# A change to a kernel

A Trainium2 kernel in Tile. Each change is traced through the code before it is run; then its result is given, and at the end why.

## The inputs

From the reference program:

~~~python
kernel_name = 'mk_flamingo_gated_d2_seqx_r4_b9f3e1'
~~~

The reference program's inputs, by name, type and shape:

~~~text
x: float32 [32, 112, 256]
ctx_512: float32 [32, 375, 128]
g_xattn: float32 [2]
g_ffn: float32 [2]
L0_xattn_Wq: float32 [256, 256]
L0_xattn_bq: float32 [256]
L0_xattn_Wk: float32 [128, 256]
L0_xattn_bk: float32 [256]
L0_xattn_Wv: float32 [128, 256]
L0_xattn_bv: float32 [256]
L0_xattn_Wo: float32 [256, 256]
L0_xattn_bo: float32 [256]
L0_ffn_wf: float32 [256, 256]
L0_ffn_uf: float32 [256, 256]
L0_ffn_bf: float32 [256]
L0_ffn_wi: float32 [256, 256]
L0_ffn_ui: float32 [256, 256]
L0_ffn_bi: float32 [256]
L0_ffn_wc: float32 [256, 256]
L0_ffn_uc: float32 [256, 256]
L0_ffn_bc: float32 [256]
L0_ffn_wo: float32 [256, 256]
L0_ffn_uo: float32 [256, 256]
L0_ffn_bo: float32 [256]
L0_ffn_in_c: float32 [256]
L1_xattn_Wq: float32 [256, 1024]
L1_xattn_Wk: float32 [128, 1024]
L1_xattn_Wv: float32 [128, 1024]
L1_xattn_Wo: float32 [1024, 256]
L1_xattn_bo: float32 [256]
L1_ffn_centroids: float32 [64, 256]
L1_ffn_expert_biases: float32 [64]
L1_ffn_Ws_up: float32 [256, 128]
L1_ffn_Ws_down: float32 [128, 256]
L1_ffn_W_up: float32 [64, 256, 128]
L1_ffn_W_down: float32 [64, 128, 256]
~~~

## The kernel

This version passes the check below. Parts that the changes do not touch are left out, as marked.

~~~python
from contextlib import ExitStack
import concourse.bass as bass
import concourse.tile as tile
from concourse import mybir
from concourse._compat import with_exitstack
from concourse.masks import make_identity
F32 = mybir.dt.float32
BF16 = mybir.dt.bfloat16
I32 = mybir.dt.int32
AF = mybir.ActivationFunctionType
ALU = mybir.AluOpType
AX = mybir.AxisListType
PSUM = bass.MemoryType.PSUM
DRAM = bass.MemoryType.DRAM
B, S, D = 32, 112, 256
LKV, DC = 375, 128
NH = 16
KC, NKC = 125, 3
G = 4
NG = B // G
GT = G * S
INNER = 1024
E, F, TOPK = 64, 128, 8
NT = B * S
NBLK = 216
SBLK = 2 * E
NEARLY = 16
EARLY = 5
NSURE = 136
EW = 2 * F + D
P_SLOT, P_W, P_DST, PW = D, D + 8, D + 16, D + 24
NOWHERE = 1.0e6
EPS = 1e-5
REPLACED = -3.0e38
C_BQ, C_BK, C_BV, C_INC, C_BG = 0, 2, 4, 6, 8
R_BO0, R_BOF, R_BO1, R_EB, R_G = 0, 256, 512, 768, 832
NROW = 836
@with_exitstack
def flamingo_kernel(ctx: ExitStack, tc: tile.TileContext, a: dict, out: bass.AP):
    nc = tc.nc
    const = ctx.enter_context(tc.tile_pool(name="const", bufs=1))
    ident = const.tile([128, 128], F32, tag="ident", name="ident")
    make_identity(nc, ident)
    cols = const.tile([128, 14], F32, tag="cols", name="cols")
    nc.sync.dma_start(cols, a["cols"])
    tg = const.tile([S, 4], F32, tag="tg", name="tg")
    stats = const.tile([S, B, 2], F32, tag="stats", name="stats")
    ones = const.tile([128, 128], F32, tag="ones", name="ones")
    nc.gpsimd.memset(ones, 1.0)
    ones16 = const.tile([S, 128], BF16, tag="ones16", name="ones16")
    nc.gpsimd.memset(ones16, 1.0)
    earlier = const.tile([S, S], F32, tag="earlier", name="earlier")
    nc.gpsimd.affine_select(
        earlier, ones[:S, :S], [[1, S]], ALU.is_gt, 0.0, base=0, channel_multiplier=-1
    )
    earlier16 = const.tile([S, S], BF16, tag="earlier16", name="earlier16")
    nc.vector.tensor_copy(earlier16, earlier)
    count = const.tile([128, NBLK + 2], I32, tag="count", name="count")
    nc.gpsimd.iota(count, [[128, NBLK + 2]], base=0, channel_multiplier=0)
    steps = const.tile([128, NBLK + 2], F32, tag="steps", name="steps")
    nc.vector.tensor_copy(steps, count)
    e_row32 = const.tile([128, E], I32, tag="e_row32", name="e_row32")
    nc.gpsimd.iota(e_row32, [[NT, E]], base=0, channel_multiplier=0)
    e_row128 = const.tile([128, E], F32, tag="e_row128", name="e_row128")
    e_row = const.tile([S, E], F32, tag="e_row", name="e_row")
    nc.vector.tensor_copy(e_row128, e_row32)
    nc.vector.tensor_scalar(e_row, e_row128[:S], 1.0, None, ALU.add)
    e_col32 = const.tile([128, 1], I32, tag="e_col32", name="e_col32")
    nc.gpsimd.iota(e_col32, [[0, 1]], base=0, channel_multiplier=1)
    e_col = const.tile([128, 1], F32, tag="e_col", name="e_col")
    nc.vector.tensor_copy(e_col, e_col32)
    planned32 = const.tile([B, 1], I32, tag="planned32", name="planned32")
    nc.gpsimd.iota(planned32, [[0, 1]], base=2 * (EARLY - 5), channel_multiplier=8)
    planned = const.tile([B, 1], F32, tag="planned", name="planned")
    nc.vector.tensor_copy(planned, planned32)
    place32 = const.tile([S, TOPK], I32, tag="place32", name="place32")
    nc.gpsimd.iota(place32, [[1, TOPK]], base=0, channel_multiplier=TOPK)
    place = const.tile([S, TOPK], F32, tag="place", name="place")
    nc.vector.tensor_copy(place, place32)
    seen = const.tile([S, G, E], BF16, tag="seen", name="seen")
    nc.vector.memset(seen[:, 0, :], 0.0)
    counts = const.tile([E, B], F32, tag="counts", name="counts")
    half = const.tile([S, G], F32, tag="half", name="half")
    nc.gpsimd.memset(half, -0.5)
    cent = const.tile([128, 2, E], F32, tag="cent", name="cent")
    nc.sync.dma_start(cent, a["centT"].rearrange("(c p) e -> p c e", p=128))
    dram = ctx.enter_context(tc.tile_pool(name="dram", bufs=1, space=DRAM))
    xrows = dram.tile([E * NT, PW], F32, tag="xrows", name="xrows")
    yrows = dram.tile([NT * TOPK, D], F32, tag="yrows", name="yrows")
    def disjoint(group, ins):
        tc.declare_no_dep(ins.ins, group=group, reason="other rows")
        tc.add_to_no_dep_group(group, ins.ins)
    xs = [const.tile([S, G, D], F32, tag=f"x{g}", name=f"x{g}") for g in range(NG)]
    small = ctx.enter_context(tc.tile_pool(name="small", bufs=4))
    routes = ExitStack()
    rtp = routes.enter_context(tc.tile_pool(name="route", bufs=1, side="right"))
    su = rtp.tile([128, 2, F], F32, tag="su", name="su")
    nc.gpsimd.dma_start(su, a["ws_up"].rearrange("(c p) f -> p c f", p=128))
    sdn = rtp.tile([F, D], F32, tag="sdn", name="sdn")
    nc.gpsimd.dma_start(sdn, a["ws_down"])
    attention = ExitStack()
    rows = attention.enter_context(tc.tile_pool(name="rows", bufs=1)).tile(
        [S, NROW], F32, tag="rows", name="rows"
    )
    nc.sync.dma_start(rows, a["rows"].partition_broadcast(S))
    nc.scalar.activation(tg, rows[:, R_G : R_G + 4], AF.Tanh)
    work = attention.enter_context(tc.tile_pool(name="work", bufs=2))
    def row_stats(b):
        st = small.tile([S, 6], F32, tag="bn", name=f"bn_{b}")
        nc.vector.bn_stats(st, xs[b // G][:, b % G, :])
        nc.vector.bn_aggr(stats[:, b, :], st)
    def inverse_std(rstd, g):
        of = rstd[:, g * G : g * G + G]
        nc.gpsimd.tensor_scalar(of, stats[:, g * G : g * G + G, 1], EPS, None, ALU.add)
        nc.gpsimd.tensor_tensor(of, of, half, ALU.pow)
    def normed_T(g, rstd, dst, psum, tag, pool=None, ptag="mm"):
        xn = (pool or work).tile([S, G, D], F32, tag="xn", name=f"xn_{tag}_{g}")
        for j in range(G):
            b = g * G + j
            nc.vector.tensor_scalar(
                xn[:, j, :], xs[g][:, j, :], stats[:, b, 0:1], rstd[:, b : b + 1],
                ALU.subtract, ALU.mult,
            )
        for c in range(2):
            pt = psum.tile([128, GT], F32, tag=ptag, name=f"ptx_{tag}_{g}_{c}")
# ... lines 126 to 130 left out
    def gated(b, branch, gate):
        xb = xs[b // G][:, b % G, :]
        nc.vector.scalar_tensor_tensor(xb, branch, tg[:, gate : gate + 1], xb, ALU.mult, ALU.add)
    def output_rows(pools, tag, b, oT, w, nchunk, bias, gate):
        po = pools["ps_m"].tile([S, D], F32, tag="mm", name=f"po_{tag}_{b}")
        for c in range(nchunk):
            nc.tensor.matmul(
                po, oT[:, c, :], w[:, c, :], start=(c == 0), stop=(c == nchunk - 1)
            )
        t = work.tile([S, D], F32, tag="t", name=f"to_{tag}_{b}")
        nc.vector.tensor_tensor(t, po, rows[:, bias : bias + D], ALU.add)
        gated(b, t, gate)
        row_stats(b)
    def route(b, pool, psum):
        xb = xs[b // G][:, b % G, :]
        late = b >= B - 2
        side = nc.vector if late else nc.gpsimd
        before, after = seen[:, b % G, :], seen[:, (b + 1) % G, :]
        rs = small.tile([S, 1], F32, tag="rs", name=f"rs_{b}")
        nc.gpsimd.tensor_scalar(rs, stats[:, b, 1:2], EPS, None, ALU.add)
        nc.gpsimd.tensor_tensor(rs, rs, half[:, :1], ALU.pow)
        row = pool.tile([S, PW], F32, tag="row", name=f"row_{b}", bufs=3)
        side.tensor_scalar(
            row[:, :D], xb, stats[:, b, 0:1], rs, ALU.subtract, ALU.mult
        )
        nc.gpsimd.tensor_scalar(
            row[:, P_DST : P_DST + TOPK], place, float(b * S * TOPK), None, ALU.add
        )
        yield
        yield
        yield
        xT = pool.tile([128, 2, S], F32, tag="xTr", name=f"xTr_{b}")
        pt = psum.tile([128, 2, S], F32, tag="mm", name=f"ptr_{b}")
# ... lines 164 to 168 left out
        pu = psum.tile([128, S + E], F32, tag="mm", name=f"pu_{b}")
        u, aff = pu[:, :S], pu[:S, S:]
        for k in range(2):
            nc.tensor.matmul(aff, xT[:, k, :], cent[:, k, :], start=(k == 0), stop=(k == 1))
        for k in range(2):
            nc.tensor.matmul(u, su[:, k, :], xT[:, k, :], start=(k == 0), stop=(k == 1))
        def mat(name, dtype=F32, cols=E):
            return pool.tile([S, cols], dtype, tag=name, name=f"{name}_{b}")
# ... lines 177 to 180 left out
        hs = pool.tile([F, S], F32, tag="hs", name=f"hs_{b}")
        nc.scalar.activation(hs, u, AF.Tanh, scale=0.5)
        nc.vector.tensor_tensor(biased, aff, rows[:, R_EB : R_EB + E], ALU.add)
        nc.vector.scalar_tensor_tensor(hs, hs, 1.0, u, ALU.add, ALU.mult)
        yield
        top = mat("top", cols=TOPK)
        nc.vector.max(top, biased)
        nc.vector.match_replace(rest, top, biased, REPLACED)
        nc.vector.tensor_tensor(chosen, rest, biased, ALU.not_equal)
        side.tensor_scalar(w, w, 1.0, None, ALU.add)
        side.tensor_tensor(after, before, chosen, ALU.add)
        yield
        po = psum.tile([S, D + E + 1], F32, tag="mm", name=f"pos_{b}")
        pr = po[:, D : D + E]
        nc.tensor.matmul(pr, earlier16, chosen, start=True, stop=False)
        nc.tensor.matmul(pr, ones16[:, :S], before, start=False, stop=True)
        nc.tensor.matmul(po[:, :D], hs, sdn, start=True, stop=True)
        if b > 0:
            pn = po[:E, D + E :]
            nc.tensor.matmul(pn, before, ones16[:, 0:1], start=True, stop=True)
            nc.vector.tensor_copy(counts[:, b - 1 : b], pn)
        nc.vector.reciprocal(w, w)
        side.tensor_tensor(w, w, chosen, ALU.mult)
        nc.vector.tensor_tensor(slot, pr, e_row, ALU.add)
        side.tensor_tensor(slot, slot, chosen, ALU.mult)
        yield
        nc.vector.scalar_tensor_tensor(xb, po[:, :D], tg[:, 3:4], xb, ALU.mult, ALU.add)
        tot = mat("wtot", cols=1)
        nc.vector.tensor_reduce(tot, w, AX.X, ALU.add)
        nc.vector.tensor_scalar(tot, tot, 1e-8, 2.0, ALU.add, ALU.mult)
        nc.vector.reciprocal(tot, tot)
        slots = mat("slots", cols=TOPK)
        at = pool.tile([S, TOPK], I32, tag="at", name=f"at_{b}", bufs=3)
        nc.vector.max(slots, slot)
        nc.vector.tensor_scalar(row[:, P_SLOT : P_SLOT + TOPK], slots, -1.0, None, ALU.add)
        side.tensor_scalar(w, w, tot, None, ALU.mult)
        yield
        pick = mat("pick", cols=TOPK * E)
        pick = pick.rearrange("p (k e) -> p k e", e=E)
        nc.vector.tensor_tensor(
            pick, slot.unsqueeze(1).to_broadcast([S, TOPK, E]),
            slots.unsqueeze(2).to_broadcast([S, TOPK, E]), ALU.is_equal,
        )
        side.tensor_tensor(
            pick, pick, w.unsqueeze(1).to_broadcast([S, TOPK, E]), ALU.mult
        )
        yield
        nc.vector.tensor_reduce(row[:, P_W : P_W + TOPK], pick, AX.X, ALU.add)
        for k in range(TOPK):
            nc.vector.tensor_scalar(
# ... lines 231 to 240 left out
    with ExitStack() as att:
        cpool = att.enter_context(tc.tile_pool(name="ctxT", bufs=1))
        cts = [cpool.tile([DC, G, LKV], F32, tag=f"c{g}", name=f"c{g}") for g in range(NG)]
        rstd_r, rstd_1 = (
            cpool.tile([S, B], F32, tag=f"rstd{i}", name=f"rstd_{i}") for i in range(2)
        )
        recurrence = ExitStack()
        wrp = recurrence.enter_context(tc.tile_pool(name="wr", bufs=1, side="right"))
        wg = wrp.tile([128, 2, 3 * D], F32, tag="wg", name="wg")
        ug = wrp.tile([128, 2, 3 * D], F32, tag="ug", name="ug")
        wot = wrp.tile([128, 2, D], F32, tag="wot", name="wot")
        uot = wrp.tile([128, 2, D], F32, tag="uot", name="uot")
        with ExitStack() as ph:
            wp = ph.enter_context(tc.tile_pool(name="w0", bufs=1))
            wq = wp.tile([128, 2, D], F32, tag="wq", name="wq0")
            wk = wp.tile([DC, D], F32, tag="wk", name="wk0")
            wv = wp.tile([DC, 2 * D], F32, tag="wv", name="wv0")
            wo = wp.tile([128, 2, D], F32, tag="wo", name="wo0")
# ... lines 259 to 264 left out
            one = wp.tile([128, 1], F32, tag="one", name="one0")
# ... lines 266 to 268 left out
            bq4 = wp.tile([128, 2], F32, tag="bq4", name="bq4")
            nc.vector.tensor_scalar(bq4, cols[:, C_BQ : C_BQ + 2], 0.25, None, ALU.mult)
            kTs, qps = [], []
            for i in range(6):
                kT = wp.tile([128, LKV], F32, tag=f"kT{i}", name=f"kT0_{i}")
                nc.vector.tensor_copy(kT, one.to_broadcast([128, LKV]))
                kTs.append(kT)
            for i in range(2):
                qp = wp.tile([128, 4, GT], F32, tag=f"qp{i}", name=f"qp0_{i}")
# ... lines 278 to 280 left out
            for i in range(2):
                v = wp.tile([KC, NKC, NH, 32], F32, tag=f"v{i}", name=f"v0_{i}")
# ... lines 283 to 286 left out
            for i in range(3):
                nm = wp.tile([S, 4, 32], F32, tag=f"nm{i}", name=f"nm0_{i}")
                nc.gpsimd.memset(nm, 0.0)
                nms.append(nm)
            pp = ph.enter_context(tc.tile_pool(name="p0", bufs=2))
            kvp = ph.enter_context(tc.tile_pool(name="kv0", bufs=2))
            ps_s = ph.enter_context(tc.tile_pool(name="ps_s0", bufs=5, space=PSUM))
            ps_m = ph.enter_context(tc.tile_pool(name="ps_m0", bufs=3, space=PSUM))
# ... lines 295 to 300 left out
            def inputs(n):
                b, g = n // 4, n % 4
                if n == 1:
                    nc.gpsimd.dma_start(xs[1], a["x"][G : 2 * G].rearrange("b s d -> s b d"))
                if g == 2 and b + G < B:
                    nc.gpsimd.dma_start(
                        cts[b // G + 1][:, b % G, :], a["ctxT"][:, b + G, :]
                    )
                if g == 3 and b + 2 * G < B:
                    nc.gpsimd.dma_start(xs[b // G + 2][:, b % G, :], a["x"][b + 2 * G])
                if g == 0 and 8 <= b < 24 and b % 2 == 0:
                    nc.gpsimd.dma_start(*halves[b // 2 - 4])
            bias0 = wp.tile([S, D], F32, tag="bias0", name="bias0")
            nc.gpsimd.tensor_scalar(bias0, rows[:, R_BO0 : R_BO0 + D], tg[:, 0:1], None, ALU.mult)
            rss, xns = {}, {}
            def rstd0(g):
                rs = rss[g] = small.tile([S, G], F32, tag="rs", name=f"rs0_{g}")
                nc.gpsimd.tensor_scalar(
                    rs, stats[:, g * G : g * G + G, 1], EPS, None, ALU.add
                )
                nc.gpsimd.tensor_tensor(rs, rs, half, ALU.pow)
            def normed0(g, j, engine=nc.gpsimd):
                if j == 0:
                    xns[g] = work.tile([S, G, D], F32, tag="xn", name=f"xn_a0_{g}")
                xj = xs[g][:, j, :]
                engine.tensor_scalar(
                    xns[g][:, j, :], xj, stats[:, g * G + j, 0:1], rss[g][:, j : j + 1],
                    ALU.subtract, ALU.mult,
                )
                nc.gpsimd.tensor_tensor(xj, xj, bias0, ALU.add)
            def turned0(g, c):
                if c == 0:
                    xTs[g] = kvp.tile([128, 2, GT], F32, tag="xT", name=f"xTa_{g}", bufs=1)
                pt = ps_m.tile([128, GT], F32, tag="mm", name=f"ptx_a0_{g}_{c}")
                for j in range(G):
                    nc.tensor.transpose(
                        pt[:, j * S : (j + 1) * S], xns[g][:, j, c * 128 : (c + 1) * 128],
                        ident[:S, :S],
                    )
                nc.scalar.copy(xTs[g][:, c, :], pt)
            def queries0(g, i, queue=nc.sync):
                pq = ps_m.tile([128, GT], F32, tag="mm", name=f"pq0_{g}_{i}")
# ... lines 343 to 347 left out
                q = kvp.tile([128, GT], F32, tag="q", name=f"q0_{g}_{i}")
# ... lines 349 to 354 left out
            def keys0(n):
                b, i = n // 4, n % 4 // 2
                pk = ps_m.tile([128, LKV], F32, tag="mm", name=f"pk0_{n}")
# ... lines 358 to 361 left out
                k = kvp.tile([128, LKV], F32, tag="k", name=f"k0_{n}")
# ... lines 363 to 369 left out
            def values0(b, kc):
                pv = ps_m.tile([KC, 2, NH // 2, 16], F32, tag="mm", name=f"pv0_{b}_{kc}")
                for r in range(2):
                    nc.tensor.matmul(
                        pv[:, r], cts[b // G][:, b % G, kc * KC : (kc + 1) * KC],
                        wv_of[:, r, r], start=True, stop=True,
                    )
                nc.scalar.copy(
                    vs[b % 2][:, kc, :, :16].rearrange("p (a r) j -> p r a j", r=2), pv
                )
            def quad(n, js, m, ks):
                if 0 <= n < 4 * B:
                    b, g, j0 = n // 4, n % 4, n // 4 % G * S
                    for j in js:
                        sc = ps_s.tile([S, LKV], F32, tag="s", name=f"sc0_{n}_{j}")
# ... lines 385 to 391 left out
                if 0 <= m < 4 * B:
                    if m not in pTs:
                        pTs[m] = pp.tile([KC, 4, NKC, S], F32, tag="pT", name=f"pT0_{m}")
                    st = {
                        j: ps_s.tile([KC, NKC, S], F32, tag="s", name=f"st0_{m}_{j}") for j in ks
# ... lines 397 to 406 left out
            def with_max(n):
                b, g, j0 = n // 4, n % 4, n // 4 % G * S
                pm = ps_m.tile([128, S], F32, tag="mm", name=f"pm0_{n}")
                nc.tensor.transpose(
                    pm, nms[n % 3].rearrange("p h j -> p (h j)"), ident[:S, :S]
                )
                qa = qas[n] = kvp.tile([128, S], F32, tag="qa", name=f"qa_{n}", bufs=3)
                nc.vector.tensor_tensor(
                    qa, pm, qps[b // G % 2][:, g, j0 : j0 + S], ALU.add
                )
            def values_of(n):
# ... lines 418 to 420 left out
                if g == 0:
                    outs[b] = kvp.tile([128, 4, S], F32, tag="oU", name=f"oU_{b}")
                po = ps_m.tile([128, S], F32, tag="mm", name=f"pav0_{n}")
# ... lines 424 to 430 left out
            def divided(b):
                oU = outs[b]
                pn = ps_m.tile([S, NH, 32], F32, tag="mm", name=f"pn_{b}")
                for g in range(4):
                    nc.tensor.transpose(pn[:, 4 * g : 4 * g + 4, :], oU[:, g, :], ident)
                def rest():
                    inv = small.tile([S, NH], F32, tag="inv0", name=f"inv0_{b}")
                    nc.vector.reciprocal(inv, pn[:, :, 16])
                    on = outs[b] = kvp.tile([S, NH, 16], F32, tag="on", name=f"on_{b}")
                    nc.vector.tensor_tensor(
                        on, pn[:, :, :16], inv.unsqueeze(2).to_broadcast([S, NH, 16]), ALU.mult
                    )
                return rest
            def turned_back(b):
                on = outs[b].rearrange("p h j -> p (h j)")
                pb = ps_m.tile([128, 2, S], F32, tag="mm", name=f"pb0_{b}")
                for c in range(2):
                    nc.tensor.transpose(pb[:, c, :], on[:, c * 128 : (c + 1) * 128], ident[:S, :S])
                def rest():
                    oT = outs[b] = kvp.tile([128, 2, S], F32, tag="oT", name=f"oT0_{b}")
                    nc.vector.tensor_tensor(
                        oT, pb, cols[:, C_BV : C_BV + 2].unsqueeze(2).to_broadcast([128, 2, S]),
                        ALU.add,
                    )
                return rest
            def output0(b):
                oT = outs.pop(b)
                po = ps_m.tile([S, D], F32, tag="mm", name=f"po_a0_{b}")
                for c in range(2):
                    nc.tensor.matmul(po, oT[:, c, :], wo[:, c, :], start=(c == 0), stop=(c == 1))
                xb = xs[b // G][:, b % G, :]
                return lambda: nc.vector.scalar_tensor_tensor(
                    xb, po, tg[:, 0:1], xb, ALU.mult, ALU.add
                )
# ... lines 465 to 517 left out
        w1 = att.enter_context(tc.tile_pool(name="w1", bufs=1))
        wq = w1.tile([128, 2, INNER], F32, tag="wq", name="wq1")
        wk = w1.tile([DC, INNER], F32, tag="wk", name="wk1")
        wv = w1.tile([DC, INNER], F32, tag="wv", name="wv1")
        wo = w1.tile([128, 8, D], F32, tag="wo", name="wo1")
# ... lines 523 to 526 left out
        with ExitStack() as ph:
            wp = ph.enter_context(tc.tile_pool(name="xr", bufs=1))
            rp = ph.enter_context(tc.tile_pool(name="r", bufs=2))
            blank = wp.tile([128, PW], F32, tag="blank", name="blank")
# ... lines 531 to 536 left out
            ps_g = ph.enter_context(tc.tile_pool(name="ps_g", bufs=2, space=PSUM))
            ps_m = ph.enter_context(tc.tile_pool(name="ps_mr", bufs=2, space=PSUM))
            xTs = []
            def norm_r(g):
                xT = wp.tile([128, 2, GT], F32, tag=f"xT{g}", name=f"xTr_{g}")
                normed_T(g, rstd_r, xT, ps_m, "r")
                xTs.append(xT)
            def from_x(u, m):
                t = 2 * u
                if m == 0:
                    ps[u] = [
                        ps_g.tile([128, 2, 2 * S], F32, tag=f"g{q}", name=f"pg{q}_{u}")
# ... lines 549 to 558 left out
            cT = rp.tile([128, 2, S], F32, tag="c", name="c_init")
# ... lines 560 to 565 left out
            for t in range(B):
# ... lines 567 to 570 left out
                for q in range(3):
# ... lines 572 to 578 left out
                    gt = rp.tile([128, 2, S], F32, tag=f"gate{q}", name=f"gate{q}_{t}")
# ... lines 580 to 590 left out
                cT = rp.tile([128, 2, S], F32, tag="c", name=f"c_{t}")
                nc.vector.tensor_tensor(cT, tanh_g, sig_f, ALU.add)
            pc = ps_m.tile([S, D], F32, tag="mm", name="pc")
            for k in range(2):
                nc.tensor.matmul(pc, cT[:, k, :], uot[:, k, :], start=(k == 0), stop=(k == 1))
            cterm = rp.tile([S, D], F32, tag="cterm", name="cterm", bufs=1)
            nc.vector.tensor_tensor(cterm, pc, rows[:, R_BOF : R_BOF + D], ALU.add)
            for t in range(B):
                po = ps_m.tile([S, D], F32, tag="mm", name=f"ph_{t}")
# ... lines 600 to 604 left out
                h = work.tile([S, D], F32, tag="t", name=f"h_{t}")
# ... lines 606 to 614 left out
        with ExitStack() as ph:
            pp = ph.enter_context(tc.tile_pool(name="p1", bufs=2))
            kvp = ph.enter_context(tc.tile_pool(name="kv1", bufs=2))
            ps_s = ph.enter_context(tc.tile_pool(name="ps_s1", bufs=4, space=PSUM))
            ps_m = ph.enter_context(tc.tile_pool(name="ps_m1", bufs=3, space=PSUM))
            ps_o = ph.enter_context(tc.tile_pool(name="ps_o1", bufs=1, space=PSUM))
# ... lines 621 to 624 left out
            N = 4 * B
            def normed1(g, j):
                if g >= NG:
                    return
                if j == 0:
                    xns[g] = work.tile([S, G, D], F32, tag="xn", name=f"xn_a1_{g}")
                b = g * G + j
                nc.vector.tensor_scalar(
                    xns[g][:, j, :], xs[g][:, j, :], stats[:, b, 0:1], rstd[:, b : b + 1],
                    ALU.subtract, ALU.mult,
                )
            def turned1(g, c):
                if g >= NG:
                    return
                if c == 0:
                    xTs[g] = kvp.tile([128, 2, GT], F32, tag="xT", name=f"xTb_{g}", bufs=1)
                pt = ps_m.tile([128, GT], F32, tag="mm", name=f"ptx_a1_{g}_{c}")
                for j in range(G):
                    nc.tensor.transpose(
                        pt[:, j * S : (j + 1) * S], xns[g][:, j, c * 128 : (c + 1) * 128],
                        ident[:S, :S],
                    )
                nc.vector.tensor_copy(xTs[g][:, c, :], pt)
            def queries1(h, c):
                if c == 0:
                    qTs[h] = kvp.tile([128, 8, 2 * S], F32, tag="qT", name=f"qT1_{h}")
                xT, t0 = xTs[h // 2], h % 2 * 2 * S
                pq = ps_m.tile([128, 2 * S], F32, tag="mm", name=f"pq1_{h}_{c}")
                for k in range(2):
                    nc.tensor.matmul(
                        pq, wq[:, k, c * 128 : (c + 1) * 128], xT[:, k, t0 : t0 + 2 * S],
                        start=(k == 0), stop=(k == 1),
                    )
                nc.vector.tensor_scalar(qTs[h][:, c, :], pq, 0.125, None, ALU.mult)
            def keys1(n, i):
                if n >= N:
                    return
                b, c = n // 4, n % 4 * 2 + i
                if i == 0:
                    kTs[n] = kvp.tile([128, 2, LKV], F32, tag="kT", name=f"kT1_{n}")
                pk = ps_m.tile([128, LKV], F32, tag="mm", name=f"pk1_{n}_{i}")
                nc.tensor.matmul(
                    pk, wk[:, c * 128 : (c + 1) * 128], cts[b // G][:, b % G, :],
                    start=True, stop=True,
                )
                nc.scalar.copy(kTs[n][:, i, :], pk)
            def values1(n, lo, m):
# ... lines 672 to 675 left out
                if lo == 0:
                    vs[n] = kvp.tile([KC, NKC, 256], F32, tag="v", name=f"v1_{n}", bufs=3)
                pv = ps_m.tile([KC, m, 256], F32, tag="mm", name=f"pv1_{n}_{lo}")
# ... lines 679 to 687 left out
            def scores1(n):
# ... lines 689 to 692 left out
                p = pp.tile([S, G, LKV], F32, tag="p", name=f"p_a1_{n}")
                nmax = small.tile([S, 4], F32, tag="nmax", name=f"nmax_a1_{n}")
                tot = small.tile([S, 4], F32, tag="tot", name=f"tot_a1_{n}")
                ps[n] = p, tot
                for j in range(4):
                    i, r0 = j // 2, 64 * (j % 2)
                    sc = ps_s.tile([S, LKV], F32, tag="s", name=f"ps_a1_{n}_{j}")
# ... lines 700 to 708 left out
            def normal1(n):
                if n >= N:
                    return
                p, tot = ps[n]
                inv = small.tile([S, 4], F32, tag="inv", name=f"inv_a1_{n}")
                nc.vector.reciprocal(inv, tot)
                for j in range(4):
                    nc.vector.tensor_scalar(
                        p[:, j, :], p[:, j, :], inv[:, j : j + 1], None, ALU.mult
                    )
            def turn1(n, kc):
                if not 0 <= n < N:
                    return
                if kc == 0:
                    pTs[n] = pp.tile([KC, NKC, 4 * S], F32, tag="pT", name=f"pT_a1_{n}")
                p = ps[n][0]
                pt = ps_m.tile([KC, 4 * S], F32, tag="mm", name=f"pt_a1_{n}_{kc}")
# ... lines 726 to 734 left out
            def values_of(n):
# ... lines 736 to 739 left out
                if g == 0:
                    outs[b] = kvp.tile([128, 8, S], F32, tag="oT", name=f"oT1_{b}")
                po = ps_m.tile([128, 2, S], F32, tag="mm", name=f"pav1_{n}")
# ... lines 743 to 752 left out
            def output1(n):
# ... lines 754 to 756 left out
                if g == 0:
                    pos[b] = ps_o.tile([S, D], F32, tag="o", name=f"po_a1_{b}")
# ... lines 759 to 762 left out
                if g == 3:
                    t = work.tile([S, D], F32, tag="t", name=f"to_a1_{b}")
# ... lines 765 to 815 left out
    attention.close()
    moe = ExitStack()
    wp = moe.enter_context(tc.tile_pool(name="we", bufs=1))
    wall = wp.tile([128, E * EW], F32, tag="wall", name="wall")
    w_of = wall.rearrange("p (e c) -> p e c", c=EW)
    def weights(i, eng):
        part = slice(8 * i, 8 * i + 8)
        eng.dma_start(
            w_of[:, part, : 2 * F], a["w_up"][:, part].rearrange("p e k f -> p e (k f)")
        )
        eng.dma_start(w_of[:, part, 2 * F :], a["w_down"][:, part])
    weights(0, nc.scalar)
    weights(1, nc.sync)
    ps_x = moe.enter_context(tc.tile_pool(name="ps_x", bufs=2, space=PSUM))
    ps_h = moe.enter_context(tc.tile_pool(name="ps_h", bufs=2, space=PSUM))
    ps_v = moe.enter_context(tc.tile_pool(name="ps_v", bufs=2, space=PSUM))
    ps_y = moe.enter_context(tc.tile_pool(name="ps_y", bufs=2, space=PSUM))
    w_at = wp.tile([1, NBLK], I32, tag="w_at", name="w_at")
    x_at = wp.tile([1, NBLK], I32, tag="x_at", name="x_at")
    n_blk = wp.tile([1, 2], I32, tag="n_blk", name="n_blk")
    first = wp.tile([128, SBLK + NBLK], F32, tag="first", name="first")
    nowhere = wp.tile([128, SBLK + NBLK], F32, tag="nowhere", name="nowhere")
    total = seen[:, B % G, :]
    with tc.tile_pool(name="tables", bufs=1) as ep:
        pc = ps_x.tile([E, 1], F32, tag="x", name="pc_n")
        nc.tensor.matmul(pc, total, ones16[:, 0:1], start=True, stop=True)
        nc.vector.tensor_copy(counts[:, B - 1 : B], pc)
        n_e = counts[:, B - 1 : B]
        pn = ps_x.tile([128, E], F32, tag="x", name="pn_e")
        nc.tensor.matmul(pn, ones16, total, start=True, stop=True)
        for i in range(2):
            by_two = lambda t: t[:, :SBLK].rearrange("p (e i) -> p i e", i=2)[:, i, :]
            nc.vector.tensor_scalar(by_two(nowhere), pn, 128.0 * i, e_col, ALU.subtract, ALU.is_le)
            nc.vector.tensor_scalar(by_two(first), e_row128, 128.0 * i, e_col, ALU.add, ALU.add)
        NL = NT // 128 - 2
        above = ep.tile([E, B, NL], F32, tag="above", name="above")
        nc.vector.tensor_tensor(
            above, steps[:E, 2 : 2 + NL].unsqueeze(1).to_broadcast([E, B, NL]),
            counts.unsqueeze(2).to_broadcast([E, B, NL]), ALU.is_lt,
        )
        begun = ep.tile([E, B + 1], F32, tag="begun", name="begun")
        nc.vector.memset(begun[:, 0:1], 0.0)
        nc.vector.tensor_reduce(begun[:, 1:], above, AX.X, ALU.add)
        begins = ep.tile([E, B], F32, tag="begins", name="begins")
        nc.vector.tensor_tensor(begins, begun[:, 1:], begun[:, :B], ALU.subtract)
        pb = ps_x.tile([B, 3 * E + 1], F32, tag="x", name="pb_by")
        for k, (lhs, rhs) in enumerate((
            (begins, earlier[:E, :E]), (begins, ident[:E, :E]), (begun[:, :B], ident[:E, :E]),
            (begins, ones[:E, 0:1]),
        )):
            nc.tensor.matmul(
                pb[:, k * E : k * E + (E if k < 3 else 1)], lhs, rhs, start=True, stop=True
            )
        by = ep.tile([B, 3 * E + 1], F32, tag="by", name="by")
        nc.vector.tensor_copy(by, pb)
        pf = ps_x.tile([B, 2], F32, tag="x", name="pf_span")
        nc.tensor.matmul(pf[:, 0:1], earlier[:B, :B], by[:, 3 * E :], start=True, stop=True)
        span = ep.tile([B, 2], F32, tag="span", name="span")
        nc.vector.tensor_copy(span[:, 0:1], pf[:, 0:1])
        nc.vector.tensor_tensor(span[:, 1:2], span[:, 0:1], by[:, 3 * E :], ALU.add)
        late = ep.tile([B, 1], F32, tag="late", name="late")
        nc.vector.tensor_tensor(late, span[:, 1:2], planned, ALU.is_gt)
        pt = ps_x.tile([1, 2], F32, tag="x", name="pt_blocks")
        nc.tensor.matmul(pt[:, 0:1], by[:, 3 * E :], ones[:B, 0:1], start=True, stop=True)
        nc.tensor.matmul(
            pt[:, 1:2], late[:NEARLY], ones[:NEARLY, 0:1], start=True, stop=True
        )
        nc.vector.tensor_copy(n_blk, pt)
# ... lines 884 to 887 left out
        of_b = ep.tile([B, NBLK], F32, tag="of_b", name="of_b")
        past = ep.tile([B, NBLK], F32, tag="past", name="past")
        nc.vector.tensor_scalar(of_b, steps[:B, :NBLK], span[:, 0:1], None, ALU.is_ge)
        nc.vector.tensor_scalar(past, steps[:B, :NBLK], span[:, 1:2], None, ALU.is_ge)
        nc.vector.tensor_tensor(of_b, of_b, past, ALU.subtract)
        is_e = ep.tile([E, NBLK], F32, tag="is_e", name="is_e")
        ago = ep.tile([E, NBLK], F32, tag="ago", name="ago")
        for k, t in enumerate((is_e, ago)):
            pe = ps_x.tile([E, NBLK], F32, tag="x", name=f"pe_{k}")
# ... lines 897 to 899 left out
            if k == 0:
                nc.vector.scalar_tensor_tensor(
                    is_e, pe, 128.0, steps[:E, 1 : NBLK + 1], ALU.mult, ALU.is_equal
                )
            else:
                nc.vector.tensor_tensor(ago, pe, is_e, ALU.mult)
        base = ep.tile([E, 4], F32, tag="base", name="base")
        nc.vector.tensor_scalar(base[:, 0:1], e_col[:E], float(EW), None, ALU.mult)
        nc.vector.tensor_scalar(base[:, 1:2], e_col[:E], float(NT), None, ALU.mult)
        nc.vector.memset(base[:, 2:3], 128.0)
        nc.vector.tensor_copy(base[:, 3:4], n_e)
        of = []
        for i in range(4):
            wide = ep.tile([E, 128], F32, tag=f"wide{i}", name=f"wide_{i}")
            nc.vector.tensor_scalar(wide, ones[:E], base[:, i : i + 1], None, ALU.mult)
            pg = ps_x.tile([128, NBLK], F32, tag="x", name=f"pg_{i}")
            nc.tensor.matmul(pg, wide, ago if i == 2 else is_e, start=True, stop=True)
            if i == 0:
                nc.vector.tensor_copy(w_at, pg[0:1, :])
            else:
                t = ep.tile([128, NBLK], F32, tag=f"of{i}", name=f"of_{i}")
                nc.vector.tensor_copy(t, pg)
                of.append(t)
        region, start, n_of = of
        nc.vector.tensor_scalar(start, start, 256.0, None, ALU.add)
        at = first[:, SBLK:]
        nc.vector.tensor_scalar(at, n_of, -128.0, None, ALU.add)
        nc.vector.tensor_tensor(at, at, start, ALU.min)
        nc.vector.tensor_scalar(at, at, 0.0, None, ALU.max)
        pos = ep.tile([128, NBLK], F32, tag="pos", name="pos")
# ... lines 930 to 936 left out
        nc.vector.tensor_scalar(nowhere, nowhere, NOWHERE + 1, -1.0, ALU.mult, ALU.add)
    routes.close()
    ep = moe.enter_context(tc.tile_pool(name="blocks", bufs=2, side="right"))
    live, owns = {}, {}
    def rows_in(n):
        x = ep.tile([128, 2, PW], F32, tag="xblk", name=f"xblk_{n}", bufs=4)
        if n < E:
            nc.sync.dma_start(
                x, xrows[n * NT : n * NT + 256, :].rearrange("(i p) c -> p i c", p=128)
            )
        else:
            for i in range(2):
                e = 2 * n + i - SBLK
                at = nc.sync.value_load(x_at[0:1, e : e + 1], min_val=0, max_val=E * NT - 128)
                nc.sync.dma_start(x[:, i, :], xrows[bass.ds(at, 128), :])
        live[n] = [x]
    def turned(n):
        x = live[n][0]
        px = ps_x.tile([128, 2, 2, 128], F32, tag="x", name=f"px_{n}")
        for i in range(2):
            for k in range(2):
                nc.tensor.transpose(px[:, i, k, :], x[:, i, k * 128 : (k + 1) * 128], ident)
        xT = ep.tile([128, 2, 2, 128], F32, tag="xbT", name=f"xbT_{n}", bufs=3)
        nc.scalar.copy(xT, px)
        mine = small.tile([128, 2, 8], F32, tag="mine", name=f"mine_{n}")
# ... lines 962 to 965 left out
        both = small.tile([128, 2, 2, 8], F32, tag="both", name=f"both_{n}")
# ... lines 967 to 970 left out
        own = small.tile([128, 2, 2], F32, tag="own", name=f"own_{n}", bufs=10)
        dst = small.tile([128, 2], I32, tag="dst", name=f"dst_{n}", bufs=10)
        nc.vector.tensor_reduce(own, both, AX.X, ALU.add)
        nc.vector.tensor_tensor(dst, own[:, :, 1], nowhere[:, 2 * n : 2 * n + 2], ALU.max)
        live[n] = [xT]
        owns[n] = own, dst
    def up(n):
        xT = live[n][0]
        ph = ps_h.tile([128, 2, F], F32, tag="h", name=f"ph_{n}")
        ats = []
        if n < E:
# ... lines 982 to 986 left out
            ats = [n * EW + 2 * F] * 2
        for i in range(2 if E <= n else 0):
            e = 2 * n + i - SBLK
            at = nc.tensor.value_load(w_at[0:1, e : e + 1], min_val=0, max_val=(E - 1) * EW)
            ats.append(at + 2 * F)
            for k in range(2):
                nc.tensor.matmul(
# ... lines 994 to 996 left out
        h = ep.tile([128, 2, F], F32, tag="h", name=f"h_{n}", bufs=3)
        nc.scalar.activation(h, ph, AF.Tanh, scale=0.5)
        nc.vector.scalar_tensor_tensor(h, h, 1.0, ph, ALU.add, ALU.mult)
        live[n] = [h, ats]
    def hidden_turned(n):
        h = live[n][0]
        pv = ps_v.tile([F, 2, 128], F32, tag="v", name=f"pv_{n}")
        for i in range(2):
            nc.tensor.transpose(pv[:, i, :], h[:, i, :], ident)
        hT = ep.tile([F, 2, 128], F32, tag="hT", name=f"hT_{n}", bufs=3)
        nc.vector.tensor_copy(hT, pv)
        live[n][0] = hT
    def down(n):
        hT, ats = live.pop(n)
        own, dst = owns.pop(n)
        py = ps_y.tile([128, 2, D], F32, tag="y", name=f"py_{n}")
        for i in range(2):
# ... lines 1014 to 1016 left out
        y = ep.tile([128, 2, D], F32, tag="yblk", name=f"yblk_{n}", bufs=3)
# ... lines 1018 to 1020 left out
        if n < E:
            nc.vector.tensor_scalar(
                y[:, 1, :], py[:, 1, :], own[:, 1, 0:1], None, ALU.mult
            )
        else:
            nc.scalar.activation(
                y[:, 1, :], py[:, 1, :], AF.Copy, scale=own[:, 1, 0:1]
            )
        for i in range(2):
            scatter = nc.gpsimd.indirect_dma_start(
                out=yrows[:, :],
                out_offset=bass.IndirectOffsetOnAxis(
                    ap=dst[:, i : i + 1], axis=0
                ),
                in_=y[:, i, :], in_offset=None,
                bounds_check=NT * TOPK - 1, oob_is_err=False,
            )
            tc.declare_no_dep(
                scatter.ins, group="sums", reason="these tokens have no more rows to come"
            )
            disjoint("yrows", scatter)
    def early_sums(t):
        b, k = t // 4, t % 4
        def half(i):
            if b < NEARLY:
                y = ep.tile([S, 4, D + 8], F32, tag=f"y{i}", name=f"y{i}_{b}", bufs=1)[:, :, :D]
                tc.add_to_no_dep_group("sums", results_in(b, y, 4 * i, 4).ins)
                live["y", b, i] = y
        def add(a, c):
            nc.vector.tensor_tensor(a, a, c, ALU.add)
        if k == 0:
            half(1)
            if 0 < b <= NEARLY:
                y = live["y", b - 1, 0]
                add(y[:, 0:2], y[:, 2:4])
        if k == 1 and 0 < b <= NEARLY:
            y, xb = live["y", b - 1, 0], xs[(b - 1) // G][:, (b - 1) % G, :]
            add(y[:, 0], y[:, 1])
            nc.vector.scalar_tensor_tensor(xb, y[:, 0], tg[:, 3:4], xb, ALU.mult, ALU.add)
        if k == 1:
            half(0)
        if k == 2 and b % 2 == 0 and 0 < b <= NEARLY:
            results_out(b - 2)
        if k == 3 and b < NEARLY:
            for i in range(0, 4, 2):
                add(live["y", b, 0][:, i : i + 2], live["y", b, 1][:, i : i + 2])
    def run(lo, hi, early=False):
        with tc.manual_schedule(engines={
            nc.tensor.engine, nc.vector.engine, nc.scalar.engine, nc.sync.engine,
        }):
            for n in range(lo, min(lo + 3, hi)):
                rows_in(n)
            for n in range(lo, hi + 6):
                if n + 3 < hi:
                    rows_in(n + 3)
                if n % 8 == 0 and n < 48:
                    weights(2 + n // 8, nc.sync)
                if n < hi:
                    turned(n)
                if lo <= n - 2 < hi:
                    up(n - 2)
                if lo <= n - 4 < hi:
                    if n - 4 < E:
                        down(n - 4)
                    else:
                        hidden_turned(n - 4)
                if lo <= n - 6 < hi and E <= n - 6:
                    down(n - 6)
                if early and n >= E + EARLY:
                    early_sums(n - E - EARLY)
    def results_in(b, y, k=0, n=TOPK):
        rows = yrows[b * S * TOPK : (b + 1) * S * TOPK, :].rearrange("(p k) d -> p k d", k=TOPK)
        return nc.sync.dma_start(y, rows[:, k : k + n])
    def results_out(b):
        nc.scalar.dma_start(
            out[b : b + 2].rearrange("b s d -> s b d"), xs[b // G][:, b % G : b % G + 2, :]
        )
    def sums(lo, hi):
        with tc.tile_pool(name="sum", bufs=4) as ep, tc.manual_schedule(
            engines={nc.vector.engine}
        ):
            ys = {}
            for b in range(lo, hi + 1):
                if b < hi:
                    y = ys[b] = ep.tile([S, TOPK, D + 8], F32, tag="y8", name=f"y8_{b}")[:, :, :D]
                    results_in(b, y)
                    nc.vector.tensor_tensor(y[:, 0:4], y[:, 0:4], y[:, 4:8], ALU.add)
                    nc.gpsimd.tensor_tensor(y[:, 0:2], y[:, 0:2], y[:, 2:4], ALU.add)
                if b > lo:
                    c = b - 1
                    y, xb = ys.pop(c), xs[c // G][:, c % G, :]
                    nc.vector.tensor_tensor(y[:, 0], y[:, 0], y[:, 1], ALU.add)
                    nc.vector.scalar_tensor_tensor(
                        xb, y[:, 0], tg[:, 3:4], xb, ALU.mult, ALU.add
                    )
                    if c % 2 == 1:
                        results_out(c - 1)
    sure = (SBLK + NSURE) // 2
    is_late = nc.values_load(n_blk[0:1, 1:2], min_val=0, max_val=NEARLY)
    with tc.If(is_late < 1):
        run(0, sure, early=True)
    with tc.If(is_late > 0):
        run(0, sure)
    found = nc.values_load(n_blk[0:1, 0:1], min_val=0, max_val=NBLK)
    with tc.If(found > NSURE):
        run(sure, (SBLK + NBLK) // 2)
    moe.close()
    with tc.If(is_late > 0):
        sums(0, NEARLY)
    sums(NEARLY, B)
def kernel(**inputs):
    import numpy as np
# ... lines 1133 to 1135 left out
    def col(*names):
        return [i[n].reshape(2, 128).T for n in names]
# ... lines 1138 to 1141 left out
    arrays = {
        "x": i["x"],
        "ctxT": i["ctx_512"].transpose(2, 0, 1),
        "cols": np.concatenate(
            col("L0_xattn_bq", "L0_xattn_bk", "L0_xattn_bv", "L0_ffn_in_c",
                "L0_ffn_bc", "L0_ffn_bi", "L0_ffn_bf"), 1),
        "rows": np.concatenate(
            [i[n] for n in ("L0_xattn_bo", "L0_ffn_bo", "L1_xattn_bo",
                            "L1_ffn_expert_biases", "g_xattn", "g_ffn")]),
# ... lines 1151 to 1170 left out
    aps = {
        k[3:]: nc.dram_tensor(k, v.shape, mybir.dt.from_np(v.dtype), kind="ExternalInput").ap()
        for k, v in arrays.items()
    }
    out = nc.dram_tensor("out", (B, S, D), F32, kind="ExternalOutput").ap()
    with tile.TileContext(nc) as tc:
        flamingo_kernel(tc, aps, out)
    return run(nc, [arrays], core_ids=[0]).results[0]["out"]
~~~

## The check

Each version is built for the chip and then run in the instruction-level simulator with its race detector on. The run must end, and the outputs must be finite and agree with the reference within bounds. A version can fail by a data race, a semaphore race, a deadlock, NaN or inf, wrong values, a read of memory that it has not written, or a refusal by the build. The simulator fills memory that was never written with NaN and refuses most reads of bytes that still belong to an earlier tile. Tile gives a tile its slot at its first write; tiles of one tag take their slots in the order in which the code first writes them, while other ready work may be reordered; a deadlock over slots is found when the kernel is built. The race detector takes semaphore waits and drains, with what follows from them, as order. Queue order serves between TensorE's matmuls and transposes, except in the row-tile case below; on another engine it does not order a compute instruction's write after an earlier compute instruction's read, whatever the distance. It also counts as data races, when nothing orders them, two engines on one PSUM bank and 32-partition quadrant, reads included; two matmuls from different row tiles of one tiling mode into one bank and quadrant; and two Pool instructions in which different Q7 cores both read or both write the same 16 partitions, the cores being counted from each operand's start partition. A wait on an engine's compute instruction covers its earlier compute instructions. Most reads of SBUF or PSUM bytes last written under another tensor's name are refused, padding included.

## Change 1, to the kernel above

~~~diff
--- before.py
+++ after.py
@@ -25,7 +25,8 @@
 NBLK = 216
 SBLK = 2 * E
 NEARLY = 16
-EARLY = 5
+EARLY = 8
+LAG = 3
 NSURE = 136
 EW = 2 * F + D
 P_SLOT, P_W, P_DST, PW = D, D + 8, D + 16, D + 24
@@ -39,50 +40,52 @@
 def flamingo_kernel(ctx: ExitStack, tc: tile.TileContext, a: dict, out: bass.AP):
     nc = tc.nc
     const = ctx.enter_context(tc.tile_pool(name="const", bufs=1))
+    routes = ExitStack()
+    rtp = routes.enter_context(tc.tile_pool(name="route", bufs=1, side="right"))
     ident = const.tile([128, 128], F32, tag="ident", name="ident")
     make_identity(nc, ident)
     cols = const.tile([128, 14], F32, tag="cols", name="cols")
     nc.sync.dma_start(cols, a["cols"])
     tg = const.tile([S, 4], F32, tag="tg", name="tg")
     stats = const.tile([S, B, 2], F32, tag="stats", name="stats")
-    ones = const.tile([128, 128], F32, tag="ones", name="ones")
+    ones = rtp.tile([128, 128], F32, tag="ones", name="ones")
     nc.gpsimd.memset(ones, 1.0)
-    ones16 = const.tile([S, 128], BF16, tag="ones16", name="ones16")
+    ones16 = rtp.tile([S, 128], BF16, tag="ones16", name="ones16")
     nc.gpsimd.memset(ones16, 1.0)
-    earlier = const.tile([S, S], F32, tag="earlier", name="earlier")
+    earlier = rtp.tile([S, S], F32, tag="earlier", name="earlier")
     nc.gpsimd.affine_select(
         earlier, ones[:S, :S], [[1, S]], ALU.is_gt, 0.0, base=0, channel_multiplier=-1
     )
-    earlier16 = const.tile([S, S], BF16, tag="earlier16", name="earlier16")
+    earlier16 = rtp.tile([S, S], BF16, tag="earlier16", name="earlier16")
     nc.vector.tensor_copy(earlier16, earlier)
-    count = const.tile([128, NBLK + 2], I32, tag="count", name="count")
+    count = rtp.tile([128, NBLK + 2], I32, tag="count", name="count")
     nc.gpsimd.iota(count, [[128, NBLK + 2]], base=0, channel_multiplier=0)
-    steps = const.tile([128, NBLK + 2], F32, tag="steps", name="steps")
+    steps = rtp.tile([128, NBLK + 2], F32, tag="steps", name="steps")
     nc.vector.tensor_copy(steps, count)
-    e_row32 = const.tile([128, E], I32, tag="e_row32", name="e_row32")
+    e_row32 = rtp.tile([128, E], I32, tag="e_row32", name="e_row32")
     nc.gpsimd.iota(e_row32, [[NT, E]], base=0, channel_multiplier=0)
-    e_row128 = const.tile([128, E], F32, tag="e_row128", name="e_row128")
-    e_row = const.tile([S, E], F32, tag="e_row", name="e_row")
+    e_row128 = rtp.tile([128, E], F32, tag="e_row128", name="e_row128")
+    e_row = rtp.tile([S, E], F32, tag="e_row", name="e_row")
     nc.vector.tensor_copy(e_row128, e_row32)
     nc.vector.tensor_scalar(e_row, e_row128[:S], 1.0, None, ALU.add)
     e_col32 = const.tile([128, 1], I32, tag="e_col32", name="e_col32")
     nc.gpsimd.iota(e_col32, [[0, 1]], base=0, channel_multiplier=1)
     e_col = const.tile([128, 1], F32, tag="e_col", name="e_col")
     nc.vector.tensor_copy(e_col, e_col32)
-    planned32 = const.tile([B, 1], I32, tag="planned32", name="planned32")
-    nc.gpsimd.iota(planned32, [[0, 1]], base=2 * (EARLY - 5), channel_multiplier=8)
-    planned = const.tile([B, 1], F32, tag="planned", name="planned")
+    planned32 = rtp.tile([B, 1], I32, tag="planned32", name="planned32")
+    nc.gpsimd.iota(planned32, [[0, 1]], base=2 * (EARLY - 5 - LAG), channel_multiplier=8)
+    planned = rtp.tile([B, 1], F32, tag="planned", name="planned")
     nc.vector.tensor_copy(planned, planned32)
-    place32 = const.tile([S, TOPK], I32, tag="place32", name="place32")
+    place32 = rtp.tile([S, TOPK], I32, tag="place32", name="place32")
     nc.gpsimd.iota(place32, [[1, TOPK]], base=0, channel_multiplier=TOPK)
-    place = const.tile([S, TOPK], F32, tag="place", name="place")
+    place = rtp.tile([S, TOPK], F32, tag="place", name="place")
     nc.vector.tensor_copy(place, place32)
-    seen = const.tile([S, G, E], BF16, tag="seen", name="seen")
+    seen = rtp.tile([S, G, E], BF16, tag="seen", name="seen")
     nc.vector.memset(seen[:, 0, :], 0.0)
     counts = const.tile([E, B], F32, tag="counts", name="counts")
-    half = const.tile([S, G], F32, tag="half", name="half")
+    half = rtp.tile([S, G], F32, tag="half", name="half")
     nc.gpsimd.memset(half, -0.5)
-    cent = const.tile([128, 2, E], F32, tag="cent", name="cent")
+    cent = rtp.tile([128, 2, E], F32, tag="cent", name="cent")
     nc.sync.dma_start(cent, a["centT"].rearrange("(c p) e -> p c e", p=128))
     dram = ctx.enter_context(tc.tile_pool(name="dram", bufs=1, space=DRAM))
     xrows = dram.tile([E * NT, PW], F32, tag="xrows", name="xrows")
@@ -92,8 +95,6 @@
         tc.add_to_no_dep_group(group, ins.ins)
     xs = [const.tile([S, G, D], F32, tag=f"x{g}", name=f"x{g}") for g in range(NG)]
     small = ctx.enter_context(tc.tile_pool(name="small", bufs=4))
-    routes = ExitStack()
-    rtp = routes.enter_context(tc.tile_pool(name="route", bufs=1, side="right"))
     su = rtp.tile([128, 2, F], F32, tag="su", name="su")
     nc.gpsimd.dma_start(su, a["ws_up"].rearrange("(c p) f -> p c f", p=128))
     sdn = rtp.tile([F, D], F32, tag="sdn", name="sdn")
@@ -937,9 +938,9 @@
         nc.vector.tensor_scalar(nowhere, nowhere, NOWHERE + 1, -1.0, ALU.mult, ALU.add)
     routes.close()
     ep = moe.enter_context(tc.tile_pool(name="blocks", bufs=2, side="right"))
-    live, owns = {}, {}
+    live, owns, scatters = {}, {}, []
     def rows_in(n):
-        x = ep.tile([128, 2, PW], F32, tag="xblk", name=f"xblk_{n}", bufs=4)
+        x = ep.tile([128, 2, PW], F32, tag="xblk", name=f"xblk_{n}", bufs=5)
         if n < E:
             nc.sync.dma_start(
                 x, xrows[n * NT : n * NT + 256, :].rearrange("(i p) c -> p i c", p=128)
@@ -1014,7 +1015,7 @@
             nc.tensor.matmul(
                 py[:, i, :], hT[:, i, :], wall[:, bass.ds(ats[i], D)], start=True, stop=True
             )
-        y = ep.tile([128, 2, D], F32, tag="yblk", name=f"yblk_{n}", bufs=3)
+        y = ep.tile([128, 2, D], F32, tag="yblk", name=f"yblk_{n}", bufs=4)
         nc.scalar.activation(
             y[:, 0, :], py[:, 0, :], AF.Copy, scale=own[:, 0, 0:1]
         )
@@ -1039,40 +1040,45 @@
                 scatter.ins, group="sums", reason="these tokens have no more rows to come"
             )
             disjoint("yrows", scatter)
+            scatters.append(scatter)
     def early_sums(t):
         b, k = t // 4, t % 4
         def half(i):
             if b < NEARLY:
                 y = ep.tile([S, 4, D + 8], F32, tag=f"y{i}", name=f"y{i}_{b}", bufs=1)[:, :, :D]
-                tc.add_to_no_dep_group("sums", results_in(b, y, 4 * i, 4).ins)
+                read = results_in(b, y, 4 * i, 4)
+                for scatter in scatters[-2 * LAG :]:
+                    tc.declare_no_dep(read.ins, scatter.ins, reason="rows of later tokens")
+                for scatter in scatters[-2 * LAG - 16 : -2 * LAG]:
+                    tc.add_manual_dep(read.ins, scatter.ins.name, mybir.DependencyInfo(mybir.DependencyClass.Sync, mybir.DependencyReason.DATA), reason="rows of these tokens")
+                tc.add_to_no_dep_group("sums", read.ins)
                 live["y", b, i] = y
         def add(a, c):
             nc.vector.tensor_tensor(a, a, c, ALU.add)
-        if k == 0:
-            half(1)
-            if 0 < b <= NEARLY:
-                y = live["y", b - 1, 0]
+        c = b - 1
+        if 0 <= c < NEARLY and k < 2:
+            y, z = live["y", c, 0], live["y", c, 1]
+            if k == 0:
+                add(y[:, 0:2], z[:, 0:2])
+                add(y[:, 2:4], z[:, 2:4])
+            else:
+                xb = xs[c // G][:, c % G, :]
                 add(y[:, 0:2], y[:, 2:4])
-        if k == 1 and 0 < b <= NEARLY:
-            y, xb = live["y", b - 1, 0], xs[(b - 1) // G][:, (b - 1) % G, :]
-            add(y[:, 0], y[:, 1])
-            nc.vector.scalar_tensor_tensor(xb, y[:, 0], tg[:, 3:4], xb, ALU.mult, ALU.add)
-        if k == 1:
-            half(0)
+                add(y[:, 0], y[:, 1])
+                nc.vector.scalar_tensor_tensor(xb, y[:, 0], tg[:, 3:4], xb, ALU.mult, ALU.add)
+        if k < 2:
+            half(1 - k)
         if k == 2 and b % 2 == 0 and 0 < b <= NEARLY:
             results_out(b - 2)
-        if k == 3 and b < NEARLY:
-            for i in range(0, 4, 2):
-                add(live["y", b, 0][:, i : i + 2], live["y", b, 1][:, i : i + 2])
     def run(lo, hi, early=False):
         with tc.manual_schedule(engines={
             nc.tensor.engine, nc.vector.engine, nc.scalar.engine, nc.sync.engine,
         }):
-            for n in range(lo, min(lo + 3, hi)):
+            for n in range(lo, min(lo + 4, hi)):
                 rows_in(n)
-            for n in range(lo, hi + 6):
-                if n + 3 < hi:
-                    rows_in(n + 3)
+            for n in range(lo, hi + 7):
+                if n + 4 < hi:
+                    rows_in(n + 4)
                 if n % 8 == 0 and n < 48:
                     weights(2 + n // 8, nc.sync)
                 if n < hi:
~~~

### Trace

1. Hunks in order.
- `EARLY` goes from 5 to 8; `LAG = 3` is new.
- `routes`/`rtp` (pool `route`, bufs=1, side right) opens straight after `const`. `ones`, `ones16`, `earlier`, `earlier16`, `count`, `steps`, `e_row32`, `e_row128`, `e_row`, `planned32`, `planned`, `place32`, `place`, `seen`, `half`, `cent` move from `const` to `rtp`. The base of `planned32` becomes `2 * (EARLY - 5 - LAG)`.
- The old opening of `rtp` is removed; `su` and `sdn` stay in it.
- New list `scatters`; tag `xblk` bufs 4 to 5.
- Tag `yblk` bufs 3 to 4.
- `down` appends each scatter. `half(i)` adds `declare_no_dep` against the last 6 scatters and a Sync `add_manual_dep` on the 16 before them. The adds on `y0`/`y1` move to k=0 and k=1 of the next b.
- `run`: prefetch depth 3 to 4, loop end `hi + 6` to `hi + 7`.

2. Is a moved tile read after `routes.close()`? The code after it uses `ident`, `tg`, `xs` (all `const`), `nowhere`, `w_at`, `x_at`, `n_blk`, `wall` (pool `we`). The name `half` in `early_sums` is the local function, not the tile. `total = seen[:, B % G, :]`, `steps`, `ones`, `earlier`, `planned` are read last in the `tables` block, which ends before `routes.close()`. Parts of `turned` and `down` are left out. In the printed lines every reader of a moved tile precedes the close.

3. `planned`: base 2·(8−5−3) = 0, earlier 2·(5−5) = 0. The values 8·b and so `is_late` are as before.

4. SBUF per partition in the expert phase. Leaving `const`: `ones` 512, `ones16` 256, `earlier` 448, `earlier16` 224, `count` 872, `steps` 872, `e_row32`, `e_row128`, `e_row` 768 together, `planned` pair 8, `place` pair 64, `seen` 512, `half` 16, `cent` 512: 5064 bytes before padding. Added in `blocks`: one `xblk` slot 2·280·4 = 2240 and one `yblk` slot 2·256·4 = 2048, together 4288. The expert phase shrinks by about 776 bytes; before the close the same tiles only sit on the other side. No PSUM pool is touched.

5. Slots of `xblk`. The prologue loads 0..3, trip 0 loads block 4 and then runs `turned(0)`: five live, bufs=5. Trip n loads n+4 into the slot of block n−1, whose printed reader `turned(n-1)` was traced one trip earlier. `yblk` only gains a slot. Neither tag can form a cycle.

6. Loop end. `sure` = (128+136)/2 = 132, so n runs to 138 and t = n − 72 runs 0..66. At t=66, b=16, k=2: `results_out(14)` writes rows 14 and 15. The passing code had n to 137, t = n − 69 to 68, which also covers 66. The sums of c=15 happen at t=64 and 65, ahead of t=66. All sixteen early rows get stored.

7. The sums by hand. t=0 loads `y1_0`, t=1 loads `y0_0`. t=4 (b=1, c=0) adds `z` into `y` in two parts, then `half(1)` writes `y1_1` into the single `y1` slot, after both reads of `y1_0` are traced. t=5 folds 4 to 2 to 1, updates `xb`, then `half(0)` takes the `y0` slot. At b=16 `half` does nothing. All eight rows enter once, and each bufs=1 slot is released by instructions traced before its next writer. All operands are fp32 SBUF from partition 0, legal on VectorE.

8. Which scatters does a read cover? At t=4b, n = 72+4b; `down(n-6)` has just traced block 66+4b. The last 6 scatters belong to blocks 64+4b..66+4b, the 16 before to blocks 56+4b..63+4b. For b=0 there are 134 scatters (blocks 0..63 by n=67, blocks 64..66 at n=70..72); indices 112..127 are blocks 56..63. Dynamic block n holds entries 2(n−64) and 2(n−64)+1, so blocks through 63+4b hold entries below 8b = `planned`. `late` checks `span[:, 1:2] > planned`, so on the early branch the rows of sequence b lie in blocks up to 63+4b. The passing code read at n=69+4b, after `down(63+4b)`: the same bound. The exempted six carry only later tokens, if the left-out table lines order entries by sequence as `span` suggests.

9. Direction of the manual edge. Does `tc.add_manual_dep(read.ins, scatter.ins.name, ...)` make the read wait? The signature is `add_manual_dep(from_inst, to_inst.name, ...)`, and `issue_after(ins)` is described as adding an edge "to `ins` from each instruction" that comes after it. So the from side is the dependent one, and the read waits on the scatter. Read the other way, the read's own dependence on those scatters would close a cycle; the wording favours the first reading. The name passed belongs to the instruction traced earlier, which fits.

10. Do scatters older than the 22 stay ordered before the read? No line removes the read's ordinary dependence on earlier writers of `yrows`: the group exemption `declare_no_dep(scatter.ins, group="sums")` concerns scatters traced after a read joins the group. Independently, a scatter of block m reads `yblk_m`, and the writer of `yblk_{m+4}` waits for that DMA to finish; scatter m+4 waits on that writer. So completion of blocks 56+4b..59+4b implies completion of every earlier block by a chain of semaphore waits. This matters, since the Trainium skill, DMA: Bandwidth & Descriptors, states that DMAs on one queue are not ordered and only the completion semaphore counts. The chain together with the 16 explicit edges covers all blocks through 63+4b.

11. The six unordered scatters against the read. They write `yrows[:, :]` by index while the read takes rows b·896..(b+1)·896−1. By step 8 their destinations are later tokens' rows, or are pushed past `bounds_check` by the max with `nowhere` and dropped. The bytes touched are therefore different, and every row read was written under `yrows` by a covered block. Overlap rows of clamped blocks are masked in left-out table lines, which the diff leaves alone.

12. Hang through queues? The read sits on the sync queue and waits on scatters of blocks up to 63+4b, whose `rows_in` were issued on that queue many trips earlier. The scatters depend on nothing behind the read. `scatters` keeps growing in the later `run` calls, but `early_sums` runs only in the first, where the list starts empty, so every edge stays inside the one `If` block.

13. Weighing. Pool move, space, slots, loop end and sums close on printed lines. The riskiest new access is the early read of `yrows` beside six unordered scatters; `late` against `planned` = 8b separates the rows, and the `add_manual_dep` line orders the needed ones. Remaining risks, in order: a race or unwritten read on `yrows` if a needed block escaped the edges, a build cycle if the edge ran the other way, a moved tile read in left-out lines. None is shown by the code. The forecast is a pass.

Verdict before the run: it passes the check (chance of passing: 70 in 100).

### Result

The version passed the check.

## Why change 1 passed

A near version failed with a data race:

~~~text
RaceCondition: Single-core race (core 0)
READ(yrows_110) without proper synchronization with prior op WRITE(yrows_110) that updates DMASW5_49 to 1120, but this READ only waited on DMASW5_49 >= 1104. Both are SDMA packets (numbered per (queue, engine) ring, over the whole run, in the order their producers registered them): prior is packet #557 on SWDGE queue 0 (qPoolDynamic) engine 0; current is packets on HWDGE queue of SP (qSPDynamicHW) engines 0,1,2,3,4,5,6,7,8,9,10,11,12,13,14,15 (#638 on engine 0): different DMA queues, and nothing but a waited semaphore orders packets across queues. Remedy: wait the earlier DMA's semaphore befor [cut]
[cut]
~~~

From that version to this one:

~~~diff
--- before.py
+++ after.py
@@ -1050,4 +1050,6 @@
                 for scatter in scatters[-2 * LAG :]:
                     tc.declare_no_dep(read.ins, scatter.ins, reason="rows of later tokens")
+                for scatter in scatters[-2 * LAG - 16 : -2 * LAG]:
+                    tc.add_manual_dep(read.ins, scatter.ins.name, mybir.DependencyInfo(mybir.DependencyClass.Sync, mybir.DependencyReason.DATA), reason="rows of these tokens")
                 tc.add_to_no_dep_group("sums", read.ins)
                 live["y", b, i] = y
~~~

The weak place is the early read of `yrows` in `half(i)`. The deciding rule comes from the message and agrees with the Trainium skill, DMA: Bandwidth & Descriptors: nothing but a waited semaphore orders two DMAs on different queues.

The near version exempted the read from `scatters[-2 * LAG :]` and added nothing. Its read on the SP queue, likely `results_in`, waited for `DMASW5_49 >= 1104`. A Pool-queue write of `yrows`, likely a scatter of `down`, completes at 1120, one DMA (16) later. Both versions exempt the same six scatters, so the missed one is likely older than those. Why Tile left it unwaited is not printed; likely its wait hung on a newer, exempted scatter. The original kernel exempted no earlier scatter, so Tile's own waits covered them.

The line `tc.add_manual_dep(read.ins, scatter.ins.name, ...)` over `scatters[-2 * LAG - 16 : -2 * LAG]` restores the waits. At t=4b, n=72+4b, these are blocks 56+4b..63+4b; at t=4b+1 they are 57+4b..64+4b. Older blocks are likely covered through reuse of the four `yblk` slots. From the code, `planned` stays 8b and `late` keeps the early branch to cases where sequence b's entries end by 8b, which is block 63+4b, so the six carry later tokens' rows, if the left-out table lines keep that order. The chip: not run.

The trace in hindsight. Step 8 decided it, with step 13 naming the `add_manual_dep` line; its counts (134 scatters, indices 112..127, blocks 56..63) recount correctly.

Step 10 is false in "No line removes the read's ordinary dependence on earlier writers of `yrows`": with the `declare_no_dep` loop and no manual edges, the read waited for 1104 where 1120 was needed. The edges are necessary, not a second cover. The `yblk` chain in that step stands.

Step 9 inferred the edge's direction from wording; the race disappearing without a build cycle settles it. Step 12 holds only for the read at t=4b in "waits on scatters of blocks up to 63+4b": at t=4b+1 the edges reach block 64+4b, which is harmless because that block's `rows_in` is also issued many trips earlier.

Steps 2, 8 and 11 rested on left-out lines of `turned`, `down` and the tables; the pass settles them for these inputs in the simulator only.

To carry over. When a change exempts a DMA read from the newest writers of a DRAM tile with `declare_no_dep`, do not assume the older writers stay waited on. List by index the writers whose rows the read needs, and find for each an explicit Sync edge or a chain of semaphore waits.
